# A change to a kernel

A Trainium2 kernel in raw Bass. Each change is traced through the code before it is run; then its result is given, and at the end why.

## The inputs

From the reference program:

~~~python
kernel_name = 'mk_vit_tower_d2_tok_img768_r4_2e6e39'
~~~

The reference program's inputs, by name, type and shape:

~~~text
x: float32 [32, 128, 192, 1]
L0_tok_dw_w: float32 [192, 1, 7, 1]
L0_tok_pw_w: float32 [192, 192]
L0_tok_pw_b: float32 [192]
L0_tok_ln_g: float32 [192]
L0_tok_ln_b: float32 [192]
L0_attn_e: float32 [2, 512, 192]
L0_attn_p: float32 [2, 512, 192]
L0_attn_ln_w: float32 [192]
L0_attn_W_qk: float32 [12, 192]
L0_attn_W_o: float32 [192, 2304]
L0_attn_wte: float32 [50257, 192]
L0_ffn_moe0_W1: float32 [192, 768]
L0_ffn_moe0_b1: float32 [768]
L0_ffn_moe0_W2: float32 [768, 192]
L0_ffn_moe0_b2: float32 [192]
L0_ffn_A1_W: float32 [5, 192, 768]
L0_ffn_A1_b: float32 [5, 768]
L0_ffn_A2_W: float32 [5, 768, 192]
L0_ffn_A2_b: float32 [5, 192]
L0_ffn_G_W: float32 [6, 192, 2]
L0_ffn_mids: int32 [64]
L1_attn_W_qkv: float32 [12, 16, 48]
L1_attn_b_qkv: float32 [12, 48]
L1_attn_W_out: float32 [192, 192]
L1_attn_b_out: float32 [192]
L1_ffn_in_weight: float32 [768, 192]
L1_ffn_in_bias: float32 [768]
L1_ffn_out_weight: float32 [768, 192]
~~~

## The kernel

This version passes the check below. Parts that the changes do not touch are left out, as marked.

~~~python
from contextlib import ExitStack
import concourse.bass as bass
from concourse import mybir
F32 = mybir.dt.float32
F32R = mybir.dt.float32r
ALU = mybir.AluOpType
ACT = mybir.ActivationFunctionType
AX = mybir.AxisListType
B, L, D = 32, 128, 192
DC = D // 2
TAPS, HALO = 7, 3
QUAD = 4
# ... lines 13 to 15 left out
H = 12
HG = 4
BANK = 512
# ... lines 19 to 24 left out
EPS_TOK, EPS_LN = 1e-6, 1e-5
# ... lines 26 to 31 left out
        for lo, hi, at in parts:
# ... lines 33 to 37 left out
FF_LOADS = 6
SCALE = float(D) ** -0.5
def f32(ap):
    return ap.bitcast(F32)
def mixing_phase(nc, io, keep):
    with ExitStack() as ctx:
        def sb(name, shape, dt=F32):
            return ctx.enter_context(nc.sbuf_tensor(name, shape, dt))
        def psum(name, shape, dt=F32):
            return ctx.enter_context(nc.psum_tensor(name, shape, dt))
        def sem(name):
            return ctx.enter_context(nc.semaphore(name))
        h, ident, nhalf, identr = keep["h"], keep["ident"], keep["nhalf"], keep["identr"]
# ... lines 51 to 58 left out
        wqk = sb("wqk", [DC, 2, H])
# ... lines 60 to 63 left out
        stats = sb("stats", [L, 2, 6])
# ... lines 65 to 71 left out
        xn = [sb(f"xn{q}", [L, 2 * D], F32R) for q in range(2)]
        xs = [sb(f"xs{q}", [L, 3, L], F32R) for q in range(2)]
        xt = [sb(f"xt{q}", [DC, 2, L]) for q in range(2)]
        ys = sb("ys", [DC, 2, H, L])
        nmax = sb("nmax", [L, 2, H])
        rsum = sb("rsum", [L, 2, H])
        rinv = sb("rinv", [L, 2, H])
        probs = sb("probs", [L, 2, H, L])
        probs_t = sb("probs_t", [L, H, L])
# ... lines 81 to 90 left out
        s_ps = psum("s_ps", [L, 3, BANK])
# ... lines 92 to 96 left out
        ff_in = sem("ff_in")
# ... lines 98 to 125 left out
        s_ready = sem("s_ready")
        maskr_ready = sem("maskr_ready")
        nmax_ready = sem("nmax_ready")
        exp_ready = sem("exp_ready")
        rinv_step = sem("rinv_step")
        rinv_ready = sem("rinv_ready")
        probs_ready = sem("probs_ready")
        pt_in_bank = sem("pt_in_bank")
        g_in_bank = sem("g_in_bank")
        pv_ready = sem("pv_ready")
        h_added = sem("h_added")
# ... lines 137 to 205 left out
            def normalise(k, q):
                pool.wait_ge(rinv_ready, k + 1)
                nc.gpsimd.tensor_tensor(probs[:, q], probs[:, q], rinv[:, q, :, None].to_broadcast([L, H, L]),
                                        ALU.mult).then_inc(probs_ready, 1)
# ... lines 210 to 239 left out
        def _(dve):
# ... lines 241 to 281 left out
            def take_xs(k, q):
                dve.wait_ge(xs_in_bank, k + 1)
                nc.vector.tensor_copy(xs[q][:].rearrange("p a b -> p (a b)"), ring[0][:, 0:3 * L]).then_inc(bank_free[0], 1)
# ... lines 285 to 288 left out
            def row_max(k, q, j):
                dve.wait_ge(s_ready, 3 * k + j + 1)
                nc.vector.tensor_reduce(nmax[:, q, HG * j:HG * j + HG], s_ps[:, j, :].rearrange("p (h l) -> p h l", l=L),
                                        AX.X, ALU.max, negate=True).then_inc(nmax_ready, 1)
            def inverse_sum(k, q):
                dve.wait_ge(exp_ready, 3 * k + 3)
                nc.vector.reciprocal(rinv[:, q, :], rsum[:, q, :]).then_inc(rinv_step, 1)
                dve.wait_ge(rinv_step, k + 1)
                nc.vector.tensor_scalar(rinv[:, q, :], rinv[:, q, :], nreg[:], None, ALU.mult).then_inc(rinv_ready, 1)
            def add_to_h(k):
                dve.wait_ge(pv_ready, k + 1)
                nc.vector.tensor_tensor(h[:, k, :], o_ps[:, 0:D], h[:, k, :], ALU.add).then_inc(h_added, 1)
# ... lines 301 to 361 left out
            def sum_heads(i):
                rows = 64 if i == 3 else L
# ... lines 364 to 400 left out
        def _(act):
# ... lines 402 to 411 left out
            def take_probs_t(k):
                for j in range(3):
                    act.wait_ge(pt_in_bank, k * 3 + (j + 1))
                    nc.scalar.activation(probs_t[:, HG * j:HG * j + HG, :].rearrange("p h l -> p (h l)"), ring[j][:],
                                         ACT.Copy).then_inc(bank_free[j], 1)
            def exps(k, q, j):
                act.wait_ge(nmax_ready, 3 * k + j + 1)
                for i in range(HG * j, HG * j + HG):
                    ins = nc.scalar.activation(probs[:, q, i, :], s_ps[:, j, L * (i % HG):L * (i % HG) + L],
                                               ACT.Exp, bias=nmax[:, q, i:i + 1], accum_out=rsum[:, q, i:i + 1])
                ins.then_inc(exp_ready, 1)
# ... lines 423 to 427 left out
            def tap0(run):
                lo, hi = conv_images(run)
                for c in range(2):
                    nc.scalar.activation(conv_part(run, c), x_pad[:, c, lo:hi, 0:L], ACT.Identity,
                                         scale=taps[:, c, 0:1]).then_inc(tap0_ready, 1)
# ... lines 433 to 472 left out
        def _(pe):
# ... lines 474 to 499 left out
            def scores(k, q):
# ... lines 501 to 514 left out
            def transpose_probs(k, q, used):
                pe.wait_ge(probs_ready, k + 1)
                for j in range(3):
                    wait_bank(j, used[j])
                    for i in range(HG):
                        ins = nc.tensor.transpose(ring[j][:, L * i:L * i + L], probs[:, q, HG * j + i, :], ident[:])
                    ins.then_inc(pt_in_bank, 1)
# ... lines 522 to 532 left out
            def attend(k, q):
                for j in range(H):
                    ins = nc.tensor.matmul(o_ps[:, 0:D], probs_t[:, j, :], g[q][:, D * j:D * j + D], start=(j == 0),
                                           stop=(j == H - 1))
                ins.then_inc(pv_ready, 1)
# ... lines 538 to 581 left out
            pe.wait_ge(h_added, 30)
# ... lines 583 to 585 left out
            pe.wait_ge(exp_ready, 3 * B)
# ... lines 587 to 595 left out
            pe.wait_ge(h_added, 31)
            attend(31, 1)
PAIR = 2
NPAIR = B // PAIR
NCLS = 6
NEXP = 5
HD = D // H
ROWS = 4
GR = H // ROWS
# ... lines 605 to 610 stand in the diff
        sp.dma_start(h[i:i + 1, lo:hi, :], res[B * q + lo:B * q + hi, t, :]).then_inc(stored, 16)
def feed_forward_phase(nc, io, keep, layer):
    with ExitStack() as ctx:
        def sb(name, shape, dt=F32):
            return ctx.enter_context(nc.sbuf_tensor(f"{name}_f{layer}", shape, dt))
        def psum(name, shape, dt=F32):
            return ctx.enter_context(nc.psum_tensor(f"{name}_f{layer}", shape, dt))
        def sem(name):
            return ctx.enter_context(nc.semaphore(f"{name}_f{layer}"))
        h, ident, nhalf, identr = keep["h"], keep["ident"], keep["nhalf"], keep["identr"]
        first = layer == 0
        T2 = PAIR * L
        raw1, raw2, b1, w1, w2 = keep["raw1"], keep["raw2"], keep["b1"], keep["w1"], keep["w2"]
        xf = sb("xf", [L, PAIR, D])
        xn = [sb(f"xn{q}", [L, PAIR, 2 * D], F32R) for q in range(2)]
        xs = [sb(f"xs{q}", [128, 3, T2], F32R) for q in range(2)]
# ... lines 627 to 629 left out
        stats = sb("stats", [L, PAIR, 6])
        mv = sb("mv", [L, 2, PAIR, 2])
        rstd = sb("rstd", [L, 2, PAIR])
        if first:
            b2, att = keep["b2"], keep["att"]
            Q, R = 3, 3 * B
# ... lines 636 to 659 left out
        rstd_ready = sem("rstd_ready")
# ... lines 661 to 663 left out
        x_in_bank = sem("x_in_bank")
# ... lines 665 to 668 left out
        g_lo = sem("g_lo")
        out_ready = sem("out_ready")
# ... lines 671 to 677 stand in the diff
            w_lo = sem("w_lo")
            w_pad = sem("w_pad")
# ... lines 680 to 686 stand in the diff
            c_rstd_ready = sem("c_rstd_ready")
            c_xf_ready = sem("c_xf_ready")
# ... lines 689 to 692 left out
            exp_ready = sem("exp_ready")
# ... lines 694 to 701 left out
        def _(sp):
            if first:
# ... lines 704 to 710 left out
                sp.dma_start(cls["gw"][:], io["gw"].rearrange("(c p) n -> p c n", c=2)).then_inc(cls_in, 16)
                for t in range(2):
# ... lines 713 to 734 stand in the diff
                sp.wait_ge(h_added, BREAK)
                store_class_tokens(sp, h, res, 0, BREAK * PAIR, res_stored)
                sp.wait_ge(res_stored, 16 * NCLS)
            else:
                out_v = io["out"].rearrange("b l d -> l b d")
                with sp.Fori(0, NPAIR) as u:
                    sp.wait_ge(h_added, u + 1)
                    sp.dma_start(out_v[:, bass.ds(u * PAIR, PAIR), :], h[:, bass.ds(u * PAIR, PAIR), :]).then_inc(stored, 16)
                sp.wait_ge(stored, 16 * NPAIR)
        @block.gpsimd
        def _(pool):
            def rstd_of(u, q):
                pool.wait_ge(stats_ready, u + 1)
                nc.gpsimd.tensor_tensor(rstd[:, q, :], mv[:, q, :, 1], nhalf[:].to_broadcast([L, PAIR]),
                                        ALU.pow).then_inc(rstd_ready, 1)
            def add_b2(u):
                pool.wait_ge(xf_ready, u * PAIR + PAIR)
                pair = bass.ds(u * PAIR, PAIR) if not isinstance(u, int) else slice(u * PAIR, u * PAIR + PAIR)
                nc.gpsimd.tensor_tensor(h[:, pair, :], h[:, pair, :], b2[:, None, :].to_broadcast([L, PAIR, D]),
                                        ALU.add).then_inc(b2_added, 1)
# ... lines 755 to 764 stand in the diff
            rstd_of(3, 1)
            rstd_of(4, 0)
            if first:
                add_b2(3)
                pool.wait_ge(c_var_ready, 1)
                nc.gpsimd.tensor_tensor(c_rstd[:], c_mv[:, :, 1], nhalf[0:R].to_broadcast([R, 2]),
                                        ALU.pow).then_inc(c_rstd_ready, 1)
# ... lines 772 to 782 left out
        def _(dve):
            def normalise(u, q):
                for i in range(PAIR):
                    nc.vector.bn_stats(stats[:, i], h[:, u * PAIR + i, :])
                    dve.drain()
                    ins = nc.vector.bn_aggr(mv[:, q, i], stats[:, i])
                ins.then_inc(stats_step, 1)
                dve.wait_ge(stats_step, u + 1)
                nc.vector.tensor_scalar(mv[:, q, :, 1], mv[:, q, :, 1], EPS_LN, None, ALU.add).then_inc(stats_ready, 1)
            def centre(u, q):
                dve.wait_ge(rstd_ready, u + 1)
                for i in range(PAIR):
                    nc.vector.tensor_scalar(xf[:, i, :], h[:, u * PAIR + i, :], mv[:, q, i, 0:1], rstd[:, q, i:i + 1],
                                            ALU.subtract, ALU.mult).then_inc(xf_ready, 1)
            def low_part(u, q):
                dve.wait_ge(xn_hi, u + 1)
                nc.vector.tensor_tensor(xn[q][:, :, D:2 * D], xf[:], f32(xn[q][:, :, 0:D]),
                                        ALU.subtract).then_inc(xn_lo, 1)
                dve.wait_ge(xn_lo, u + 1)
            def take_xs(u, q):
                for i in range(PAIR):
                    dve.wait_ge(x_in_bank, u * PAIR + (i + 1))
                    nc.vector.tensor_copy(xs[q][:, :, L * i:L * i + L],
                                          x_ps[i][:, 0:3 * L].rearrange("p (s l) -> p s l", l=L)).then_inc(xs_ready, 1)
# ... lines 807 to 810 left out
            def add_to_h(u):
                if first:
                    dve.wait_ge(b2_added, u + 1)
                dve.wait_ge(out_ready, u + 1)
                hp = h[:, bass.ds(u * PAIR, PAIR), :] if not isinstance(u, int) else h[:, u * PAIR:u * PAIR + PAIR, :]
                nc.vector.tensor_tensor(hp, out_ps[:, :, 0:D], hp, ALU.add).then_inc(half_added, 1)
                dve.wait_ge(half_added, u + 1)
                nc.vector.tensor_tensor(hp, out_ps[:, :, D:2 * D], hp, ALU.add).then_inc(h_added, 1)
# ... lines 819 to 833 left out
            def class_gates():
                dve.wait_ge(lg_in_bank, 1)
                for t in range(2):
                    for q in range(Q):
                        rows, i = slice(B * q, B * q + B), 2 * q + t
                        at = 2 * NCLS * t + 2 * i
# ... lines 840 to 890 left out
            if first:
                nc.vector.memset(f32(w1[64:128, 4, :]), 0.0).then_inc(w_pad, 1)
                dve.wait_ge(w_hi, 3)
                nc.vector.tensor_tensor(w1[:, 3, :], raw1[:, 0, :], f32(w1[:, 0, :]), ALU.subtract).then_inc(w_lo, 1)
                nc.vector.tensor_tensor(w1[0:64, 4, :], raw1[0:64, 1, :], f32(w1[0:64, 1, :]),
                                        ALU.subtract).then_inc(w_lo, 1)
# ... lines 897 to 900 left out
            if first:
                dve.wait_ge(w_hi, 4)
                nc.vector.tensor_tensor(w2[:, :, 1, :], raw2[:], f32(w2[:, :, 0, :]), ALU.subtract).then_inc(w_lo, 1)
# ... lines 904 to 908 left out
            if first:
                dve.wait_ge(tok_in, 16 * NCLS)
# ... lines 911 to 916 left out
            with dve.Fori(0, (BREAK - 2) // 2) as it:
                for q in range(2):
                    step(it * 2 + (2 + q), q, True, True, True, True, True)
            if first:
                dve.wait_ge(xt_in_bank, 1)
                nc.vector.tensor_copy(xt[:].rearrange("p c t r -> p (c t r)"), xt_ps).then_inc(xt_ready, 1)
                add_to_h(BREAK - 1)
                class_gates()
                dve.wait_ge(cls_in, 16 * (2 * NEXP + 7))
# ... lines 926 to 934 stand in the diff
            def high_part(u, q):
                act.wait_ge(xf_ready, u * PAIR + PAIR)
                nc.scalar.activation(xn[q][:, :, 0:D], xf[:], ACT.Copy).then_inc(xn_hi, 1)
            def gelu(u, q, i):
                act.wait_ge(hid_in_bank, u * 3 + (i + 1))
                if not (isinstance(u, int) and u == 0):
                    act.wait_ge(g_lo, u * 3 + (i - 2))
                for c in (2 * i, 2 * i + 1):
                    ins = nc.scalar.activation(gf[:, c, :], hid_ps[i][:, T2 * (c % 2):T2 * (c % 2) + T2], ACT.Gelu,
                                               bias=b1[:, c:c + 1])
# ... lines 945 to 947 left out
                nc.scalar.activation(gh[q][:, c], gf[:, c], ACT.Copy).then_inc(g_hi, 1)
# ... lines 949 to 956 left out
            def class_experts():
                act.wait_ge(lg_shifted, 1)
                nc.scalar.activation(ge[:], lg[:], ACT.Exp).then_inc(exp_ready, 1)
                for e in range(NEXP):
                    n = 2 * B if e < Q else R
                    for half in range(2):
                        act.wait_ge(c_hid_in_bank, 2 * e + half + 1)
# ... lines 964 to 995 left out
        def _(pe):
# ... lines 997 to 1005 left out
            def hidden(u, q):
                pe.wait_ge(xs_ready, u * PAIR + PAIR)
                for c in range(HJ):
                    bank, at = hid_ps[c // 2], T2 * (c % 2)
# ... lines 1010 to 1035 left out
            def transpose_classes():
                pe.wait_ge(c_xf_ready, 2)
                for t in range(2):
                    for c in range(2):
                        at = (2 * c + t) * R
# ... lines 1041 to 1046 left out
            def class_experts():
# ... lines 1048 to 1072 left out
                for t in range(2):
# ... lines 1074 to 1076 left out
                    for q in range(Q):
                        rows = slice(B * q, B * q + B)
# ... lines 1079 to 1111 left out
def attention_phase(nc, io, keep):
    with ExitStack() as ctx:
        def sb(name, shape, dt=F32):
            return ctx.enter_context(nc.sbuf_tensor(f"{name}_a", shape, dt))
        def psum(name, shape, dt=F32):
            return ctx.enter_context(nc.psum_tensor(f"{name}_a", shape, dt))
        def sem(name):
# ... lines 1119 to 1143 stand in the diff
        cls_stored = sem("cls_stored")
        STORED = B - 4 * PAIR
# ... lines 1146 to 1166 stand in the diff
            load_feed_forward(sp, io, keep, "ffn1", ff_in)
            sp.wait_ge(cls_stored, 16 * NCLS)
# ... lines 1169 to 1412 stand in the diff
            return ctx.enter_context(nc.sbuf_tensor(name, shape, dt))
        keep = {
            "h": sb("h", [L, B, D]),
            "ident": sb("ident", [L, L]),
            "identr": sb("identr", [L, L], F32R),
            "nhalf": sb("nhalf", [L, 1]),
            "raw1": sb("raw1", [128, 3, HID]),
            "raw2": sb("raw2", [128, HJ, D]),
            "b1": sb("b1", [128, HJ]),
            "b2": sb("b2", [L, D]),
        }
        mixing_phase(nc, io, keep)
# ... lines 1425 to 1435 stand in the diff
            def cls_sb(name, shape):
                return classes.enter_context(nc.sbuf_tensor(f"cls_{name}", shape, F32))
# ... lines 1438 to 1449 left out
def kernel(**inputs):
    import numpy as np
    import concourse.bacc as bacc
# ... lines 1453 to 1458 stand in the diff
        "pw_w": get("L0_tok_pw_w").T,
        "pw_b": get("L0_tok_pw_b")[None],
        "ln_g": get("L0_tok_ln_g")[None],
        "ln_b": get("L0_tok_ln_b")[None],
        "ln_w": get("L0_attn_ln_w")[None],
        "w_qk": get("L0_attn_W_qk").T,
        "w_o": get("L0_attn_W_o").reshape(D, H, D).transpose(2, 1, 0).reshape(D, H * D),
        "wte": get("L0_attn_wte"),
        "ffn0_w1": get("L0_ffn_moe0_W1"),
        "ffn0_b1": get("L0_ffn_moe0_b1").reshape(HJ, 128).T,
        "ffn0_w2": get("L0_ffn_moe0_W2"),
        "ffn0_b2": get("L0_ffn_moe0_b2")[None],
        "a1": get("L0_ffn_A1_W"),
        "a1b": get("L0_ffn_A1_b").reshape(NEXP, HJ, 128).transpose(2, 0, 1),
# ... lines 1473 to 1483 stand in the diff
        "ident": np.eye(L, dtype=np.float32),
        "mask": np.triu(np.full((L, L), -1e30, np.float32), 1),
        "nreg": (1.0 / np.arange(1, L + 1, dtype=np.float32))[:, None].astype(np.float32),
    }
    nc = bacc.Bacc("TRN2", target_bir_lowering=False, num_devices=1)
    io, arrays = {}, {}
# ... lines 1490 to 1492 left out
        io[name] = nc.dram_tensor(f"in_{name}", a.shape, mybir.dt.from_np(a.dtype), kind="ExternalInput").ap()
# ... lines 1494 to 1497 left out
~~~

## The check

Each version is built for the chip and then run in the instruction-level simulator with its race detector on. The run must end, and the outputs must be finite and agree with the reference within bounds. A version can fail by a data race, a semaphore race, a deadlock, NaN or inf, wrong values, a read of memory that it has not written, or a refusal by the build. The simulator fills memory that was never written with NaN and refuses most reads of bytes that still belong to an earlier tile.

## Change 1, to the kernel above

~~~diff
--- before.py
+++ after.py
@@ -605,6 +605,7 @@
 GF = ROWS * HD
 GROUP_STACK = (0, 0, 1)
 ONE = HD
+HROWS = GF + 1
 def store_class_tokens(sp, h, res, lo, hi, stored):
     for i in range(NCLS):
         q, t = i // 2, i % 2
@@ -671,7 +672,7 @@
         half_added = sem("half_added")
         h_added = sem("h_added")
         stored = sem("stored")
-        ATT_LOADS = 8 * ROWS + 2
+        ATT_LOADS = 4
         cls = keep["cls"] if first else None
         if first:
             w_hi = sem("w_hi")
@@ -680,7 +681,6 @@
             b2_added = sem("b2_added")
             tok_in = sem("tok_in")
             cls_in = sem("cls_in")
-            pads_set = sem("pads_set")
             att_in = sem("att_in")
             c_step = sem("c_step")
             c_var_ready = sem("c_var_ready")
@@ -713,22 +713,8 @@
                     sp.dma_start(cls["b_high"][:, t, :], io["a2b"][3 + t:4 + t].to_broadcast([3 * B, D])).then_inc(cls_in, 16)
                 for q in range(3):
                     sp.dma_start(cls["b_low"][B * q:B * q + B, :], io["a2b"][q:q + 1].to_broadcast([B, D])).then_inc(cls_in, 16)
-                sp.wait_ge(pads_set, 4)
-                w = io["w_qkv"].rearrange("(g p) d e -> p d g e", p=ROWS)
-                for p in range(ROWS):
-                    for at, groups in ((0, slice(0, 1)), (GF, slice(1, GR))):
-                        rows = slice(at + HD * p, at + HD * p + HD)
-                        for i in range(2):
-                            sp.dma_start(att["wqk"][rows, groups, i, 32 * p:32 * p + HD],
-                                         w[p][:, groups, HD * i:HD * i + HD]).then_inc(att_in, 16)
-                        sp.dma_start(att["wv"][rows, groups, HD * p:HD * p + HD],
-                                     w[p][:, groups, 2 * HD:3 * HD]).then_inc(att_in, 16)
-                    sp.dma_start(att["bqk"][32 * p:32 * p + HD], io["b_qk"][p]).then_inc(att_in, 16)
-                sp.dma_start(att["bv"][:], io["b_v"].to_broadcast([L, D])).then_inc(att_in, 16)
-                w = io["w_out"].rearrange("(g p d) e -> p d g e", p=ROWS, g=GR)
-                for p in range(ROWS):
-                    sp.dma_start(att["wo"][32 * p:32 * p + HD], w[p]).then_inc(att_in, 16)
-                sp.dma_start(att["wo"][ONE:ONE + 1, 0, :], io["b_out"]).then_inc(att_in, 16)
+                for key in ("wq", "wk", "wv", "wo"):
+                    sp.dma_start(att[key][:], io[f"att_{key}"]).then_inc(att_in, 16)
                 sp.wait_ge(att_in, 16 * ATT_LOADS)
                 sp.wait_ge(cls_in, 16 * (2 * NEXP + 7))
                 sp.wait_ge(res_ready, 1)
@@ -755,10 +741,6 @@
             for u in range(3):
                 rstd_of(u, u % 2)
             if first:
-                nc.gpsimd.memset(att["wqk"][:].rearrange("p g i m -> p (g i m)"), 0.0).then_inc(pads_set, 1)
-                nc.gpsimd.memset(att["wv"][:], 0.0).then_inc(pads_set, 1)
-                nc.gpsimd.memset(att["bqk"][:], 0.0).then_inc(pads_set, 1)
-                nc.gpsimd.memset(att["wo"][:], 0.0).then_inc(pads_set, 1)
                 pool.wait_ge(tok_in, 16 * NCLS)
                 for u in range(3):
                     add_b2(u)
@@ -926,9 +908,6 @@
                 class_results()
             for u in range(BREAK, NPAIR):
                 step(u, u % 2, False, u + 3 < NPAIR, u + 2 < NPAIR, u + 1 < NPAIR, not (first and u == BREAK))
-                if u == NPAIR - 3 and first:
-                    dve.wait_ge(att_in, 16 * ATT_LOADS)
-                    nc.vector.tensor_scalar(att["bqk"][:, :, 0:1], att["bqk"][:, :, 0:1], SCALE, None, ALU.mult)
             add_to_h(NPAIR - 1)
         @block.scalar
         def _(act):
@@ -1119,25 +1098,28 @@
             return ctx.enter_context(nc.semaphore(f"{name}_a"))
         h, ident, nhalf = keep["h"], keep["ident"], keep["nhalf"]
         att = keep["att"]
-        wqk, wv, bqk, bv, wo = att["wqk"], att["wv"], att["bqk"], att["bv"], att["wo"]
         raw1, raw2, w1, w2 = keep["raw1"], keep["raw2"], keep["w1"], keep["w2"]
+        GL = GR * L
+        XBUF, KBUF = 5, 3
         stats = sb("stats", [L, 6])
         mv = sb("mv", [L, 2, 2])
         rstd = sb("rstd", [L, 2])
-        xn = [sb(f"xn{q}", [L, D]) for q in range(2)]
-        xs = [sb(f"xs{q}", [128, 2, L]) for q in range(2)]
+        xp = [sb(f"xp{i}", [L, GR, ROWS, 32]) for i in range(XBUF)]
+        kt = [sb(f"kt{i}", [128, GR, L]) for i in range(KBUF)]
         qt = [sb(f"qt{q}", [128, GR, L]) for q in range(2)]
-        kt = [sb(f"kt{q}", [128, GR, L]) for q in range(2)]
-        v = [sb(f"v{q}", [L, GR, ROWS, 32]) for q in range(2)]
-        nmax = sb("nmax", [L, 2, ROWS, GR])
-        probs = sb("probs", [L, 2, ROWS * GR, L])
-        probs_t = sb("probs_t", [L, ROWS * GR, L])
-        rsum = sb("rsum", [L, 2, ROWS * GR])
-        rinv = sb("rinv", [L, 2, ROWS * GR])
+        qm = sb("qm", [128, GR, L])
+        nmax = sb("nmax", [L, GR, ROWS, 32])
+        probs_t = [sb(f"probs_t{q}", [L, ROWS, GL]) for q in range(2)]
+        ones = sb("ones", [L, 32])
+        rinv = sb("rinv", [128, GR, L])
         ot = sb("ot", [128, GR, L])
-        s_ps = psum("s_ps", [L, ROWS, BANK])
-        r_ps = [psum(f"r_ps{i}", [128, BANK]) for i in range(4)]
-        pads_set = sem("pads_set")
+        aqk = sb("aqk", [128, GR, 128])
+        mvo = sb("mvo", [128, GR, D])
+        bank = psum("bank", [128, 8, BANK])
+        O, SUM, X, Q, NEG, Y = range(6)
+        def groups(b):
+            return bank[:, b, 0:GL].rearrange("m (g l) -> m g l", g=GR)
+        set_up = sem("set_up")
         ff_in = sem("ff_in")
         w1_hi = sem("w1_hi")
         w2_hi = sem("w2_hi")
@@ -1146,21 +1128,28 @@
         aggr_step = sem("aggr_step")
         var_ready = sem("var_ready")
         rstd_ready = sem("rstd_ready")
-        xn_ready = sem("xn_ready")
+        xp_ready = sem("xp_ready")
         x_in_bank = sem("x_in_bank")
+        kt_ready = sem("kt_ready")
         q_in_bank = sem("q_in_bank")
-        k_in_bank = sem("k_in_bank")
-        v_in_bank = sem("v_in_bank")
+        qt_ready = sem("qt_ready")
         s_ready = sem("s_ready")
         nmax_ready = sem("nmax_ready")
+        nmax_in_bank = sem("nmax_in_bank")
+        qm_ready = sem("qm_ready")
+        st_ready = sem("st_ready")
         exp_ready = sem("exp_ready")
-        pt_in_bank = sem("pt_in_bank")
         o_in_bank = sem("o_in_bank")
         rinv_ready = sem("rinv_ready")
-        probs_ready = sem("probs_ready")
+        ot_ready = sem("ot_ready")
         y_in_bank = sem("y_in_bank")
-        r_free = [sem(f"r_free{i}") for i in range(4)]
+        h_added = sem("h_added")
+        aqk_in_bank = sem("aqk_in_bank")
+        mvo_in_bank = sem("mvo_in_bank")
+        aqk_ready = sem("aqk_ready")
+        mvo_ready = sem("mvo_ready")
         block = ctx.enter_context(nc.Block())
+        FIRST, LAST = -5, B + 1
         @block.sync
         def _(sp):
             store_class_tokens(sp, h, keep["cls_res"], STORED, B, cls_stored)
@@ -1169,244 +1158,202 @@
             sp.wait_ge(ff_in, 16 * FF_LOADS)
         @block.gpsimd
         def _(pool):
-            def rstd_of(k, q):
+            def rstd_of(k):
                 pool.wait_ge(var_ready, k + 1)
-                nc.gpsimd.tensor_tensor(rstd[:, q:q + 1], mv[:, q, 1:2], nhalf[:], ALU.pow).then_inc(rstd_ready, 1)
-            def normalise(k, q):
-                for half in range(2):
-                    heads = slice(H // 2 * half, H // 2 * half + H // 2)
-                    pool.wait_ge(rinv_ready, k * 2 + (half + 1))
-                    nc.gpsimd.tensor_tensor(probs[:, q, heads], probs[:, q, heads],
-                                            rinv[:, q, heads, None].to_broadcast([L, H // 2, L]),
-                                            ALU.mult).then_inc(probs_ready, 1)
-            rstd_of(0, 0)
-            rstd_of(1, 1)
-            with pool.Fori(0, (B - 2) // 2) as it:
-                for q in range(2):
-                    rstd_of(it * 2 + (2 + q), q)
-                    normalise(it * 2 + q, q)
-            normalise(B - 2, 0)
-            normalise(B - 1, 1)
+                nc.gpsimd.tensor_tensor(rstd[:, k % 2:k % 2 + 1], mv[:, k % 2, 1:2], nhalf[:],
+                                        ALU.pow).then_inc(rstd_ready, 1)
+            for i in range(XBUF):
+                nc.gpsimd.memset(xp[i][:], 0.0).then_inc(set_up, 1)
+                pool.wait_ge(set_up, 2 * i + 1)
+                nc.gpsimd.memset(xp[i][:, :, :, ONE], 1.0).then_inc(set_up, 1)
+            nc.gpsimd.memset(ones[:], 1.0).then_inc(set_up, 1)
+            nc.gpsimd.memset(nmax[:], 0.0).then_inc(set_up, 1)
+            for k in range(B // 2):
+                rstd_of(k)
+            pool.wait_ge(w1_hi, 1)
+            nc.gpsimd.tensor_tensor(w1[:, 3, :], raw1[:, 0, :], f32(w1[:, 0, :]), ALU.subtract)
+            for k in range(B // 2, B // 2 + 4):
+                rstd_of(k)
+            nc.gpsimd.tensor_tensor(w1[0:64, 4, :], raw1[0:64, 1, :], f32(w1[0:64, 1, :]), ALU.subtract)
+            for k in range(B // 2 + 4, B - 4):
+                rstd_of(k)
+            pool.wait_ge(w2_hi, 1)
+            nc.gpsimd.tensor_tensor(w2[:, :, 1, :], raw2[:], f32(w2[:, :, 0, :]), ALU.subtract)
+            for k in range(B - 4, B):
+                rstd_of(k)
         @block.vector
         def _(dve):
-            def variance(k, q):
+            def row_max(k):
+                dve.wait_ge(s_ready, k + 1)
+                for p in range(ROWS):
+                    nc.vector.tensor_reduce(nmax[:, :, p, ONE], groups(p), AX.X, ALU.max,
+                                            negate=True).then_inc(nmax_ready, 1)
+            def add_to_h(k):
+                dve.wait_ge(y_in_bank, k + 1)
+                nc.vector.tensor_tensor(h[:, k, :], bank[:, Y, 0:D], h[:, k, :], ALU.add).then_inc(h_added, 1)
+            def variance(k):
                 nc.vector.bn_stats(stats[:], h[:, k, :])
                 dve.drain()
-                nc.vector.bn_aggr(mv[:, q], stats[:]).then_inc(aggr_step, 1)
+                nc.vector.bn_aggr(mv[:, k % 2], stats[:]).then_inc(aggr_step, 1)
                 dve.wait_ge(aggr_step, k + 1)
-                nc.vector.tensor_scalar(mv[:, q, 1:2], mv[:, q, 1:2], EPS_LN, None, ALU.add).then_inc(var_ready, 1)
-            def centre(k, q):
+                nc.vector.tensor_scalar(mv[:, k % 2, 1:2], mv[:, k % 2, 1:2], EPS_LN, None, ALU.add).then_inc(var_ready, 1)
+            def subtract_max(k):
+                dve.wait_ge(nmax_in_bank, k + 1)
+                nc.vector.tensor_tensor(qm[:], groups(NEG), qt[k % 2][:], ALU.add).then_inc(qm_ready, 1)
+            def divide(k):
+                dve.wait_ge(o_in_bank, k + 1)
+                nc.vector.reciprocal(rinv[:], groups(SUM)).then_inc(rinv_ready, 1)
+                dve.wait_ge(rinv_ready, k + 1)
+                nc.vector.tensor_tensor(ot[:], groups(O), rinv[:], ALU.mult).then_inc(ot_ready, 1)
+            def centre(k):
                 dve.wait_ge(rstd_ready, k + 1)
-                nc.vector.tensor_scalar(xn[q][:], h[:, k, :], mv[:, q, 0:1], rstd[:, q:q + 1], ALU.subtract,
-                                        ALU.mult).then_inc(xn_ready, 1)
-            def take_xs(k, q):
-                dve.wait_ge(x_in_bank, k + 1)
-                nc.vector.tensor_copy(xs[q][:].rearrange("p g l -> p (g l)"), r_ps[0][:, 0:2 * L]).then_inc(r_free[0], 1)
-            def take_qk(k, q):
-                dve.wait_ge(q_in_bank, k + 1)
-                nc.vector.scalar_tensor_tensor(qt[q][:], r_ps[1][:, 0:GR * L].rearrange("p (g l) -> p g l", g=GR), SCALE,
-                                               bqk[:, :, 0:1].to_broadcast([128, GR, L]), ALU.mult,
-                                               ALU.add).then_inc(r_free[1], 1)
-                dve.wait_ge(k_in_bank, k + 1)
-                nc.vector.tensor_tensor(kt[q][:], r_ps[2][:, 0:GR * L].rearrange("p (g l) -> p g l", g=GR),
-                                        bqk[:, :, 1:2].to_broadcast([128, GR, L]), ALU.add).then_inc(r_free[2], 1)
-            def take_v(k, q):
-                dve.wait_ge(v_in_bank, k + 1)
-                nc.vector.tensor_tensor(v[q][:].rearrange("l g p d -> l (g p) d")[:, :, 0:HD],
-                                        r_ps[0][:, 0:D].rearrange("l (i d) -> l i d", i=H),
-                                        bv[:].rearrange("l (i d) -> l i d", i=H), ALU.add).then_inc(r_free[0], 1)
-            def row_max(k, q, half):
-                dve.wait_ge(s_ready, k * 2 + (half + 1))
-                nc.vector.tensor_reduce(nmax[:, q, 2 * half:2 * half + 2, :],
-                                        s_ps[:, 2 * half:2 * half + 2, 0:GR * L].rearrange(
-                                            "l p (g m) -> l p g m", g=GR),
-                                        AX.X, ALU.max, negate=True).then_inc(nmax_ready, 1)
-            def take_probs_t(k):
-                dve.wait_ge(pt_in_bank, k * 3 + 1)
-                nc.vector.tensor_copy(probs_t[:, 0:4, :].rearrange("t i l -> t (i l)"), r_ps[0][:]).then_inc(r_free[0], 1)
-            def inverse_sum(k, q, half):
-                heads = slice(H // 2 * half, H // 2 * half + H // 2)
-                dve.wait_ge(exp_ready, k * 2 + (half + 1))
-                nc.vector.reciprocal(rinv[:, q, heads], rsum[:, q, heads]).then_inc(rinv_ready, 1)
-            def add_to_h(k):
-                dve.wait_ge(y_in_bank, k + 1)
-                nc.vector.tensor_tensor(h[:, k, :], r_ps[3][:, 0:D], h[:, k, :], ALU.add).then_inc(r_free[3], 1)
-            def step(k, q, main, ahead2, ahead1, back1, back2):
-                if ahead2:
-                    variance(k + 2, q)
-                if main:
-                    row_max(k, q, 0)
-                if ahead1:
-                    take_xs(k + 1, 1 - q)
-                if ahead2:
-                    centre(k + 2, q)
-                if main:
-                    row_max(k, q, 1)
-                    inverse_sum(k, q, 0)
-                    take_v(k, q)
-                if ahead1:
-                    take_qk(k + 1, 1 - q)
-                if back2:
-                    add_to_h(k - 2)
-                if main:
-                    inverse_sum(k, q, 1)
-                if back1:
-                    take_probs_t(k - 1)
-            for q in range(2):
-                nc.vector.memset(v[q][:], 0.0).then_inc(pads_set, 1)
-            for k in range(2):
-                variance(k, k)
-                centre(k, k)
-            dve.wait_ge(pads_set, 2)
-            take_xs(0, 0)
-            take_qk(0, 0)
-            step(0, 0, True, True, True, False, False)
-            step(1, 1, True, True, True, True, False)
-            dve.wait_ge(cls_stored, 16 * NCLS)
-            with dve.Fori(0, (B - 4) // 2) as it:
-                for q in range(2):
-                    step(it * 2 + (2 + q), q, True, True, True, True, True)
-            step(B - 2, 0, True, False, True, True, True)
-            step(B - 1, 1, True, False, False, True, True)
-            dve.wait_ge(w1_hi, 1)
-            nc.vector.tensor_tensor(w1[:, 3, :], raw1[:, 0, :], f32(w1[:, 0, :]), ALU.subtract)
-            nc.vector.tensor_tensor(w1[0:64, 4, :], raw1[0:64, 1, :], f32(w1[0:64, 1, :]), ALU.subtract)
-            step(B, 0, False, False, False, True, True)
-            dve.wait_ge(w2_hi, 1)
-            nc.vector.tensor_tensor(w2[:, :, 1, :], raw2[:], f32(w2[:, :, 0, :]), ALU.subtract)
-            step(B + 1, 1, False, False, False, False, True)
+                q = k % 2
+                nc.vector.tensor_scalar(xp[k % XBUF][:].rearrange("l g p d -> l (g p) d")[:, :, 0:HD],
+                                        h[:, k, :].rearrange("l (i d) -> l i d", i=H), mv[:, q, 0:1], rstd[:, q:q + 1],
+                                        ALU.subtract, ALU.mult).then_inc(xp_ready, 1)
+            for t in range(FIRST, LAST):
+                if 0 <= t + 1 < B:
+                    row_max(t + 1)
+                if t + 5 == STORED:
+                    dve.wait_ge(cls_stored, 16 * NCLS)
+                if 0 <= t + 5 < B:
+                    variance(t + 5)
+                if t == FIRST:
+                    dve.wait_ge(set_up, 2 * XBUF + 2)
+                if 0 <= t - 1 < B:
+                    divide(t - 1)
+                if 0 <= t + 4 < B:
+                    centre(t + 4)
+                if 0 <= t + 1 < B:
+                    subtract_max(t + 1)
+                if 0 <= t - 1 < B:
+                    add_to_h(t - 1)
         @block.scalar
         def _(act):
-            def exps(k, q, half):
-                act.wait_ge(nmax_ready, k * 2 + (half + 1))
-                for p in (2 * half, 2 * half + 1):
-                    for g in range(GR):
-                        ins = nc.scalar.activation(probs[:, q, GR * p + g, :], s_ps[:, p, L * g:L * g + L], ACT.Exp,
-                                                   bias=nmax[:, q, p, g:g + 1],
-                                                   accum_out=rsum[:, q, GR * p + g:GR * p + g + 1])
-                ins.then_inc(exp_ready, 1)
-            def take_probs_t(k, i):
-                act.wait_ge(pt_in_bank, k * 3 + (i + 1))
-                nc.scalar.activation(probs_t[:, 4 * i:4 * i + 4, :].rearrange("t i l -> t (i l)"), r_ps[i][:],
-                                     ACT.Copy).then_inc(r_free[i], 1)
-            def take_o(k):
-                act.wait_ge(o_in_bank, k + 1)
-                nc.scalar.activation(ot[:].rearrange("p g l -> p (g l)"), r_ps[3][:, 0:GR * L], ACT.Identity,
-                                     bias=ident[:, ONE:ONE + 1]).then_inc(r_free[3], 1)
-            def step(k, q, main, back1, back2):
-                if main:
-                    exps(k, q, 0)
-                if back2:
-                    take_o(k - 2)
-                if main:
-                    exps(k, q, 1)
-                if back1:
-                    take_probs_t(k - 1, 1)
-                    take_probs_t(k - 1, 2)
-            step(0, 0, True, False, False)
-            step(1, 1, True, True, False)
-            with act.Fori(0, (B - 4) // 2) as it:
-                for q in range(2):
-                    step(it * 2 + (2 + q), q, True, True, True)
-            step(B - 2, 0, True, True, True)
-            step(B - 1, 1, True, True, True)
-            act.wait_ge(ff_in, 16 * FF_LOADS)
-            nc.scalar.activation(w1[:, 0:3, :], raw1[:], ACT.Copy).then_inc(w1_hi, 1)
-            step(B, 0, False, True, True)
-            nc.scalar.activation(w2[:, :, 0, :], raw2[:], ACT.Copy).then_inc(w2_hi, 1)
-            step(B + 1, 1, False, False, True)
+            def take_kt(k):
+                act.wait_ge(x_in_bank, k + 1)
+                nc.scalar.activation(kt[k % KBUF][:], groups(X), ACT.Copy).then_inc(kt_ready, 1)
+            def take_qt(k):
+                act.wait_ge(q_in_bank, k + 1)
+                nc.scalar.activation(qt[k % 2][:], groups(Q), ACT.Copy).then_inc(qt_ready, 1)
+            def exps(k):
+                act.wait_ge(st_ready, k + 1)
+                for p in range(ROWS):
+                    nc.scalar.activation(probs_t[k % 2][:, p, :], bank[:, ROWS + p, 0:GL], ACT.Exp).then_inc(exp_ready, 1)
+            act.wait_ge(aqk_in_bank, 1)
+            nc.scalar.activation(aqk[:], bank[:, 0:GR, 0:128], ACT.Copy, scale=SCALE).then_inc(aqk_ready, 1)
+            act.wait_ge(mvo_in_bank, 1)
+            nc.scalar.activation(mvo[:], bank[:, ROWS:ROWS + GR, 0:D], ACT.Copy).then_inc(mvo_ready, 1)
+            for t in range(FIRST, LAST):
+                if 0 <= t < B:
+                    exps(t)
+                if 0 <= t + 3 < B:
+                    take_kt(t + 3)
+                if 0 <= t + 2 < B:
+                    take_qt(t + 2)
+                if t == B // 2:
+                    act.wait_ge(ff_in, 16 * FF_LOADS)
+                    nc.scalar.activation(w1[:, 0:3, :], raw1[:], ACT.Copy).then_inc(w1_hi, 1)
+                if t == B // 2 + 4:
+                    nc.scalar.activation(w2[:, :, 0, :], raw2[:], ACT.Copy).then_inc(w2_hi, 1)
         @block.tensor
         def _(pe):
-            def wait_free(i, n):
-                if not (isinstance(n, int) and n <= 0):
-                    pe.wait_ge(r_free[i], n)
-            def transpose_x(k, q, used):
-                pe.wait_ge(xn_ready, k + 1)
-                wait_free(0, used)
-                for i in range(2):
-                    ins = nc.tensor.transpose(r_ps[0][:, L * i:L * i + L], xn[q][:, GF * i:GF * i + 128], ident[:])
-                ins.then_inc(x_in_bank, 1)
-            def project_qk(k, q, used_qk):
-                for i, ready in ((0, q_in_bank), (1, k_in_bank)):
-                    wait_free(1 + i, used_qk)
-                    for g in range(GR):
-                        ins = nc.tensor.matmul(r_ps[1 + i][:, L * g:L * g + L], wqk[:, g, i, :],
-                                               xs[q][:, GROUP_STACK[g], :], start=True, stop=True)
-                    ins.then_inc(ready, 1)
-            def project_v(k, q, used):
-                wait_free(0, used)
-                nc.tensor.matmul(r_ps[0][:, 0:2 * GF], xs[q][:, 0, :], wv[:, 0:2, :].rearrange("f g e -> f (g e)"),
-                                 start=True, stop=True)
-                nc.tensor.matmul(r_ps[0][:, 2 * GF:D], xs[q][:, 1, :], wv[:, 2, :], start=True,
-                                 stop=True).then_inc(v_in_bank, 1)
-            def scores(k, q, half):
-                if not (isinstance(k, int) and k == 0):
-                    pe.wait_ge(exp_ready, k * 2 + (half - 1))
+            def fold_weights():
                 for g in range(GR):
-                    for p in (2 * half, 2 * half + 1):
-                        rows = slice(32 * p, 32 * p + HD)
-                        ins = nc.tensor.matmul(s_ps[:, p, L * g:L * g + L], qt[q][rows, g, :], kt[q][rows, g, :],
-                                               start=True, stop=True)
-                ins.then_inc(s_ready, 1)
-            def transpose_probs(k, q, used):
-                for i in range(3):
-                    if i < 2:
-                        pe.wait_ge(probs_ready, k * 2 + (i + 1))
-                    wait_free(i, used[i])
-                    for j in range(4):
-                        ins = nc.tensor.transpose(r_ps[i][:, L * j:L * j + L], probs[:, q, 4 * i + j, :], ident[:])
-                    ins.then_inc(pt_in_bank, 1)
-            def attend(k, q, used_o):
-                wait_free(3, used_o)
+                    ins = nc.tensor.matmul(bank[:, g, 0:128], att["wq"][:, g, :], att["wk"][:, g, :], start=True,
+                                           stop=True)
+                ins.then_inc(aqk_in_bank, 1)
+                for g in range(GR):
+                    ins = nc.tensor.matmul(bank[:, ROWS + g, 0:D], att["wv"][:, g, :], att["wo"][:, g, :], start=True,
+                                           stop=True)
+                ins.then_inc(mvo_in_bank, 1)
+            def scores(k):
+                pe.wait_ge(qt_ready, k + 1)
+                pe.wait_ge(kt_ready, min(k + 2, B))
+                if k >= 3:
+                    pe.wait_ge(ot_ready, k - 2)
                 for g in range(GR):
                     for p in range(ROWS):
-                        ins = nc.tensor.matmul(r_ps[3][32 * p:32 * p + 32, L * g:L * g + L], v[q][:, g, p, :],
-                                               probs_t[:, GR * p + g, :], start=True, stop=True)
+                        rows = slice(32 * p, 32 * p + 32)
+                        ins = nc.tensor.matmul(bank[:, p, L * g:L * g + L], qt[k % 2][rows, g, :],
+                                               kt[k % KBUF][rows, g, :], start=True, stop=True)
+                ins.then_inc(s_ready, 1)
+            def scores_t(k):
+                pe.wait_ge(qm_ready, k + 1)
+                if k >= 2:
+                    pe.wait_ge(h_added, k - 1)
+                if k > 0:
+                    pe.wait_ge(exp_ready, ROWS * k)
+                for g in range(GR):
+                    for p in range(ROWS):
+                        rows = slice(32 * p, 32 * p + 32)
+                        ins = nc.tensor.matmul(bank[:, ROWS + p, L * g:L * g + L], kt[k % KBUF][rows, g, :],
+                                               qm[rows, g, :], start=True, stop=True)
+                ins.then_inc(st_ready, 1)
+            def attend(k, scored):
+                pe.wait_ge(exp_ready, ROWS * (k + 1))
+                pe.wait_ge(nmax_ready, ROWS * (scored - 1) + 1)
+                for g in range(GR):
+                    for p in range(ROWS):
+                        nc.tensor.matmul(bank[32 * p:32 * p + 32, O, L * g:L * g + L], xp[k % XBUF][:, g, p, :],
+                                         probs_t[k % 2][:, p, L * g:L * g + L], start=True, stop=True)
+                pe.wait_ge(nmax_ready, ROWS * (scored - 1) + 2)
+                for p in range(ROWS):
+                    ins = nc.tensor.matmul(bank[32 * p:32 * p + 32, SUM, 0:GL], ones[:], probs_t[k % 2][:, p, :],
+                                           start=True, stop=True)
                 ins.then_inc(o_in_bank, 1)
-            def project_out(k, used):
-                wait_free(3, used)
+            def transpose_x(k, scored):
+                if k == 0:
+                    pe.wait_ge(aqk_ready, 1)
+                pe.wait_ge(xp_ready, k + 1)
+                if scored > 0:
+                    pe.wait_ge(nmax_ready, ROWS * (scored - 1) + 3)
+                if k > 0:
+                    pe.wait_ge(kt_ready, k)
                 for g in range(GR):
-                    ins = nc.tensor.matmul(r_ps[3][:, 0:D], ot[:, g, :], wo[:, g, :], start=(g == 0), stop=(g == GR - 1))
+                    ins = nc.tensor.transpose(groups(X)[:, g], xp[k % XBUF][:, g].rearrange("l p d -> l (p d)"), ident[:])
+                ins.then_inc(x_in_bank, 1)
+            def project_q(k, scored):
+                pe.wait_ge(kt_ready, k + 1)
+                if k > 0:
+                    pe.wait_ge(qt_ready, k)
+                if scored > 0:
+                    pe.wait_ge(nmax_ready, ROWS * scored)
+                for g in range(GR):
+                    ins = nc.tensor.matmul(groups(Q)[:, g], aqk[:, g, :], kt[k % KBUF][:, g, :], start=True, stop=True)
+                ins.then_inc(q_in_bank, 1)
+            def transpose_nmax(k, weighted):
+                pe.wait_ge(nmax_ready, ROWS * (k + 1))
+                if k == 0:
+                    pe.wait_ge(mvo_ready, 1)
+                if weighted > 0:
+                    pe.wait_ge(exp_ready, ROWS * (weighted - 1) + 1)
+                for g in range(GR):
+                    ins = nc.tensor.transpose(groups(NEG)[:, g], nmax[:, g].rearrange("l p d -> l (p d)"), ident[:])
+                ins.then_inc(nmax_in_bank, 1)
+            def project_out(k, weighted):
+                pe.wait_ge(ot_ready, k + 1)
+                pe.wait_ge(exp_ready, ROWS * (weighted - 1) + 2)
+                for g in range(GR):
+                    ins = nc.tensor.matmul(bank[:, Y, 0:D], ot[:, g, :], mvo[:, g, :], start=(g == 0), stop=(g == GR - 1))
                 ins.then_inc(y_in_bank, 1)
-            def step(k, q, main, ahead1, back1, back2, r0, r12, r3):
-                if main:
-                    last_qk = r12 - 1 if back2 else r12
-                    pe.wait_ge(r_free[1], last_qk)
-                    pe.wait_ge(r_free[2], last_qk)
-                    scores(k, q, 0)
-                if back2:
-                    pe.wait_ge(r_free[0], r0)
-                    pe.wait_ge(r_free[1], r12)
-                    pe.wait_ge(r_free[2], r12)
-                    attend(k - 2, q, r3)
-                if ahead1:
-                    transpose_x(k + 1, 1 - q, r0)
-                    r0 = r0 + 1
-                if main:
-                    scores(k, q, 1)
-                    project_v(k, q, r0)
-                    r0 = r0 + 1
-                if ahead1:
-                    project_qk(k + 1, 1 - q, r12)
-                    r12 = r12 + 1
-                if back2:
-                    project_out(k - 2, r3 + 1)
-                if back1:
-                    transpose_probs(k - 1, 1 - q, (r0, r12, r12))
-            transpose_x(0, 0, 0)
-            pe.wait_ge(r_free[0], 1)
-            project_qk(0, 0, 0)
-            step(0, 0, True, True, False, False, 1, 1, 0)
-            for k in range(1, 4):
-                step(k, k % 2, True, True, True, k > 1, 3 * k, 2 * k, 2 * k - 4)
-            with pe.Fori(0, (B - 6) // 2) as it:
-                for q in range(2):
-                    step(it * 2 + (4 + q), q, True, True, True, True, it * 6 + (12 + 3 * q), it * 4 + (8 + 2 * q),
-                         it * 4 + (4 + 2 * q))
-            step(B - 2, 0, True, True, True, True, 3 * B - 6, 2 * B - 4, 2 * B - 8)
-            step(B - 1, 1, True, False, True, True, 3 * B - 3, 2 * B - 2, 2 * B - 6)
-            step(B, 0, False, False, True, True, 3 * B - 1, 2 * B - 1, 2 * B - 4)
-            step(B + 1, 1, False, False, False, True, 3 * B, 2 * B, 2 * B - 2)
+            fold_weights()
+            for t in range(FIRST, LAST):
+                scored, weighted = min(max(t + 2, 0), B), min(max(t + 1, 0), B)
+                if 0 <= t + 1 < B:
+                    scores(t + 1)
+                if 0 <= t < B:
+                    scores_t(t)
+                if 0 <= t - 1 < B:
+                    attend(t - 1, scored)
+                if 0 <= t + 3 < B:
+                    transpose_x(t + 3, scored)
+                if 0 <= t + 2 < B:
+                    project_q(t + 2, scored)
+                if 0 <= t + 1 < B:
+                    transpose_nmax(t + 1, weighted)
+                if 0 <= t - 1 < B:
+                    project_out(t - 1, weighted)
 def program(nc, io):
     with ExitStack() as ctx:
         def sb(name, shape, dt=F32):
@@ -1425,11 +1372,10 @@
         keep["w1"] = sb("w1", [128, 5, HID], F32R)
         keep["w2"] = sb("w2", [128, HJ, 2, D], F32R)
         keep["att"] = {
-            "wqk": sb("wqk_a", [2 * GF, GR, 2, 128]),
-            "wv": sb("wv_a", [2 * GF, GR, GF]),
-            "bqk": sb("bqk_a", [128, GR, 2]),
-            "bv": sb("bv_a", [L, D]),
-            "wo": sb("wo_a", [128, GR, D]),
+            "wq": sb("wq_a", [HROWS, GR, 128]),
+            "wk": sb("wk_a", [HROWS, GR, 128]),
+            "wv": sb("wv_a", [HROWS, GR, 128]),
+            "wo": sb("wo_a", [HROWS, GR, D]),
         }
         keep["cls_res"] = sb("cls_res", [3 * B, 2, D])
         with ExitStack() as classes:
@@ -1453,6 +1399,18 @@
     from concourse.bass_utils import run_bass_kernel_spmd
     def get(name):
         return np.asarray(inputs[name])
+    qkv = np.concatenate([get("L1_attn_W_qkv"), get("L1_attn_b_qkv")[:, None, :]], axis=1).reshape(H, HD + 1, 3, HD)
+    def spread(w, one):
+        out = np.zeros((ROWS, HD, GR, ROWS, 32), np.float32)
+        w = w.reshape(GR, ROWS, HD + 1, HD)
+        for p in range(ROWS):
+            out[p, :, :, p, 0:HD + 1] = w[:, p].transpose(2, 0, 1)
+        last = np.zeros((1, GR, 128), np.float32)
+        last[0, 0, ONE] = one
+        return np.concatenate([out.reshape(GF, GR, 128), last])
+    w_out = np.zeros((HROWS, GR, D), np.float32)
+    w_out[0:GF] = get("L1_attn_W_out").reshape(GR, GF, D).transpose(1, 0, 2)
+    w_out[GF, 0] = get("L1_attn_b_out")
     data = {
         "x": get("x")[..., 0].transpose(2, 0, 1),
         "dw_w": get("L0_tok_dw_w")[:, 0, :, 0],
@@ -1473,11 +1431,10 @@
         "a2": get("L0_ffn_A2_W"),
         "a2b": get("L0_ffn_A2_b"),
         "gw": get("L0_ffn_G_W").transpose(1, 0, 2).reshape(D, 2 * NCLS),
-        "w_qkv": get("L1_attn_W_qkv"),
-        "b_qk": get("L1_attn_b_qkv")[:, 0:2 * HD].reshape(GR, ROWS, 2, HD).transpose(1, 3, 0, 2),
-        "b_v": get("L1_attn_b_qkv")[:, 2 * HD:].reshape(1, D),
-        "w_out": get("L1_attn_W_out"),
-        "b_out": get("L1_attn_b_out")[None],
+        "att_wq": spread(qkv[:, :, 0], 0.0),
+        "att_wk": spread(qkv[:, :, 1], 0.0),
+        "att_wv": spread(qkv[:, :, 2], 1.0),
+        "att_wo": w_out,
         "ffn1_w1": get("L1_ffn_in_weight").T,
         "ffn1_b1": get("L1_ffn_in_bias").reshape(HJ, 128).T,
         "ffn1_w2": get("L1_ffn_out_weight"),
~~~

### Trace

1. The hunks, in order.
 - `HROWS = GF + 1` = 65 is added. `ATT_LOADS` goes from 34 to 4.
 - `pads_set`, the four pad memsets, the piecewise weight DMAs and the DVE scaling of `bqk` go. Four whole-tensor DMAs into `att["wq"/"wk"/"wv"/"wo"]` replace them.
 - The attention phase gets new buffers: `xp`×5, `kt`×3, `qt`×2, `qm`, `nmax`, `probs_t`×2, `ones`, `rinv`, `ot`, `aqk`, `mvo`. One PSUM tensor `bank` [128, 8, 512] replaces the old ones, with O, SUM, X, Q, NEG, Y = banks 0..5. The semaphores are new.
 - All five engine programs are rewritten, unrolled over `t` from -5 to 32. The w1/w2 low-part subtractions move from DVE to Pool.
 - The `att` shapes and the host-side packing (`spread`, `w_out`) change.

2. Loads. Four DMAs increment `att_in` by 16 each, 64 in total, and `sp.wait_ge(att_in, 16 * ATT_LOADS)` waits for 64. The host fills all 65 rows, zeros included, so the removed memsets have no remaining reader. The removed DVE wait goes with the removed `bqk` scaling.

3. Host packing. `out[p, :, :, p, 0:HD + 1]` has shape (16, 3, 17), and `w[:, p].transpose(2, 0, 1)` from (3, 17, 16) gives (16, 3, 17). The 17th column carries the bias and meets the constant 1 at `ONE` = 16. `wq.T @ wk` is block-diagonal over p. For the output bias, `last[0, 0, ONE] = 1` times `w_out[GF, 0]` lands in row 16 of group 0, where `ot` is sum/sum = 1. The algebra holds.

4. Max subtraction. `nmax[:, :, p, ONE]` holds the negated maximum, and the other columns are zeroed by Pool. After the transpose, `qm` carries -max in the component that multiplies the 1 in `kt`, so `scores_t` yields score minus max, transposed. `set_up` counts 2·5 + 2 = 12, and DVE waits for 12 at `t == FIRST`, before its first `centre` and `row_max`. PE reads these buffers only after DVE increments that follow this wait.

5. PSUM banks 0..3. Does `scores(t+1)` overwrite something unread? With k = t+1, `ot_ready` k-2 covers `divide(k-3)` on O and SUM. `kt_ready` k+2 covers X, and `qt_ready` k+1 covers Q. Afterwards `attend`, `transpose_x` and `project_q` wait for `nmax_ready` at 4(k)+1, +2, +3 and +4, which free banks 0, 1, 2 and 3 in that order. In `scores`, each row tile p has its own bank p, so the PSUM rule on row tiles is met. No fault here.

6. Banks 4..7. `scores_t(k)` waits for `qm_ready` k+1 (NEG), `h_added` k-1 (Y) and `exp_ready` 4k (the old scores). `transpose_nmax` waits for exp 4t+1 and `project_out` for 4t+2. At t = 32 `scores_t` is absent: does `project_out(31)` overwrite Y before `add_to_h(30)`? It waits for `ot_ready` 32, set by `divide(31)`, which stands after `add_to_h(30)` on DVE. The Trainium skill gives VectorE a strict FIFO queue, and the increment fires when that later instruction completes. Closed.

7. SBUF rings. `take_kt(t+3)` overwrites `kt` of t after `x_in_bank`, whose transpose is queued behind `scores_t(t)`; the TensorE page states that matmuls complete in program order. `centre(t+4)` overwrites `xp` of t-1 after `divide(t-1)` waited for `o_in_bank` t. `take_qt(t+2)` is behind `scores_t(t)`, which waited for `qm_ready`. These close.

8. Pool now has to supply every `rstd`. Its order is:
 - `for k in range(B // 2): rstd_of(k)`, so k = 0..15;
 - then `pool.wait_ge(w1_hi, 1)`;
 - then the first w1 subtraction;
 - then `rstd_of(16)` to `rstd_of(19)`.
 Can `w1_hi` be raised while `rstd_ready` stands at 16? Its one increment is in ACT's loop at `t == B // 2`, t = 16, after that trip's `exps(16)`, `take_kt(19)` and `take_qt(18)`.

9. The chain, followed at the first trip where it bites.
 - At t = 13 ACT runs `exps(13)` and then `take_kt(16)`, which waits for `x_in_bank` 17.
 - That increment comes from `transpose_x(16)` on PE at t = 13, which waits for `xp_ready` 17.
 - That comes from `centre(16)` on DVE at t = 12, which executes `dve.wait_ge(rstd_ready, k + 1)` with 17.
 - `rstd_ready` 17 comes only from Pool's `rstd_of(16)`, which stands behind `pool.wait_ge(w1_hi, 1)`.
 - `w1_hi` needs ACT to reach the end of t = 16, three trips beyond its own block at t = 13.
 The four engines form a closed cycle.

10. Could something break the cycle? `w1_hi` is created in this phase, and the phase's ACT program is printed whole with one increment of it. The wait and `rstd_of(16)` sit on the same in-order Pool stream, so the later instruction cannot pass the wait. `ff_in` is not at issue, because SP does not depend on this chain. For contrast, the other wait: `w2_hi` follows `rstd_of(27)`, while ACT raises it at t = 20 after `take_kt(23)`, which needs `rstd_of(23)` only. That one has slack. The first falls short: reaching t = 16 needs `rstd_of(19)`, and Pool has given only up to 15.

11. Before the block, do DVE and PE meet another fault? At t = 12 DVE has done `row_max(13)`, `variance(17)` and `divide(11)`. `variance(17)` writes `mv[:, 1]`, last used by `centre(15)`, which is finished. PE stops in `transpose_x(16)` at t = 13 at the latest. The bank and ring checks of steps 5 to 7 hold for these trips.

12. Operands. Each DVE instruction takes at most one PSUM tensor, Pool touches SBUF only, `bank` is exactly the 16 KiB of PSUM per partition, and each matmul stays within one bank (384 or 192 fp32 columns). Nothing printed points to a refusal by the build.

13. Weighing. The arithmetic, the banks and the buffers hold up. The moved w1 work puts a wait for `w1_hi` in front of `rstd_of(16)`, and ACT cannot raise `w1_hi` without `rstd_of(19)`. The cycle does not depend on timing and occurs on every schedule, around item 16 of 32. The forecast is a deadlock.

Verdict before the run: it deadlocks (chance of passing: 3 in 100).

### Result

The version deadlocked.

~~~text
DeadlockException: Deadlock detected!
simulate(): machine quiescent with 37 timeline(s) still parked — deadlock:
  core 0 I-10785: parked on SemWait { wait: SyncWait { sync_type: semaphore, id: 97, ant_name: Some("barrier_Pool_Activation_PE_DVE_SP_release"), wait_mode: sem_ge_imm, wait_value: Some(1), wait_reg: None }, receive_overhead_ns: 0 }
  core 0 I-7526: parked on SemWait { wait: SyncWait { sync_type: semaphore, id: 198, ant_name: Some("w1_hi_a"), wait_mode: sem_ge_imm, wait_value: Some(1), wait_reg: None }, receive_overhead_ns: 35 }
  core 0 I-7854: parked on SemWait { wait: SyncWait { sync_type: semaphore, id: 203, ant_name: Some("rstd_ready_a"), wait_mode: sem_ge_imm, wait_value: Some(17), wait_reg: None }, receive_overhead_ns: 7 }
[cut]
~~~

## Trying a fix

Steps 8 to 10 found this fault. I-7526 parked on `w1_hi_a` at 1 is Pool's `pool.wait_ge(w1_hi, 1)`; I-7854 parked on `rstd_ready_a` at 17 is DVE's `centre(16)`. I-10785 waits at a barrier for the rest. Pool must give `rstd_of(19)` before waiting.

~~~diff
--- before.py
+++ after.py
@@ -1169,12 +1169,12 @@
             nc.gpsimd.memset(ones[:], 1.0).then_inc(set_up, 1)
             nc.gpsimd.memset(nmax[:], 0.0).then_inc(set_up, 1)
-            for k in range(B // 2):
+            for k in range(B // 2 + 4):
                 rstd_of(k)
             pool.wait_ge(w1_hi, 1)
             nc.gpsimd.tensor_tensor(w1[:, 3, :], raw1[:, 0, :], f32(w1[:, 0, :]), ALU.subtract)
-            for k in range(B // 2, B // 2 + 4):
+            for k in range(B // 2 + 4, B // 2 + 8):
                 rstd_of(k)
             nc.gpsimd.tensor_tensor(w1[0:64, 4, :], raw1[0:64, 1, :], f32(w1[0:64, 1, :]), ALU.subtract)
-            for k in range(B // 2 + 4, B - 4):
+            for k in range(B // 2 + 8, B - 4):
                 rstd_of(k)
             pool.wait_ge(w2_hi, 1)
~~~

Pool now supplies items 0 to 19 before the `w1_hi` wait, so ACT can finish `take_kt(19)` and raise it. Items 20 to 23, 24 to 27 and 28 to 31 follow, each once; `w2_hi` at t = 20 needs only item 23. No buffer or count changes. The remaining risk is a race or a value fault in the rewritten phase, or in later trips, that the deadlock hid; the ring and bank checks of the trace make that unlikely. Chance of passing: 88 in 100.

The patched version passed the check.

The run confirms that the phase ends and its values hold, in the simulator; the patched version was not run on a chip. It cures the fault and keeps the w1/w2 work on Pool, but the w1 subtractions move four items later. "Pool must give `rstd_of(19)` before waiting" is too strong: by the code, raising `w1_hi` on ACT by the end of t = 12 would also do, since `take_kt(15)` needs `rstd_of(15)` only.

## Why change 1 failed

The deciding rule comes from the code: a wait on an in-order stream must not stand ahead of work that its own increment needs. Before the change these lines were safe because DVE, not Pool, waited for `w1_hi`, after `step(B - 1, 1, ...)`. A chip would hang too (not run): the Trainium skill's page on debugging hangs lists unsatisfiable semaphore waits as a cause.

The trace in hindsight. The forecast was right. Steps 8 and 10 decided it, with the closed cycle of step 9.

Step 9 is false in "At t = 13 ACT runs `exps(13)` and then `take_kt(16)`". DVE stops in `centre(16)` before `subtract_max(13)`, so `qm_ready` stays at 13, PE halts in `scores_t(13)`, and `exps(13)` never starts. The cycle still holds.

Step 1 is false in "All five engine programs are rewritten, unrolled over `t` from -5 to 32" and in "The semaphores are new": the SP program stands as unchanged context, Pool loops over `k`, and `x_in_bank`, `s_ready` and others are kept. It is also false in listing `qt`×2 and `ot` among the "new buffers": the diff shows both as unchanged context lines. Nothing later rests on these points.

Step 12 is false in "(384 or 192 fp32 columns)". `scores`, `scores_t`, the `attend` matmuls into `O`, `project_q` and the first `fold_weights` group write 128, still within one bank.

The patched version settles, for the simulator, the bank and ring checks of steps 4 to 7. It also bears out step 10 on `w2_hi`, whose wait still follows `rstd_of(27)`. No step decided anything from left-out lines.

To carry over. When side work gated by another engine's late increment is inserted into a producer's in-order loop, count how many producer items that other engine needs before its increment, and check that the wait stands after them.
